# A change to a kernel

A Trainium2 kernel in raw Bass. Each change is traced through the code before it is run; then its result is given, and at the end why.

## The inputs

From the reference program:

~~~python
kernel_name = 'mk_decoder_postln_d2_seqx_r8_5cd9e2'
~~~

The reference program's inputs, by name, type and shape:

~~~text
x: float32 [32, 64, 128]
ctx_1024: float32 [32, 64, 128]
L0_attn_ln1_g: float32 [128]
L0_attn_ln1_b: float32 [128]
L0_attn_ln2_g: float32 [128]
L0_attn_ln2_b: float32 [128]
L0_attn_W1: float32 [128, 512]
L0_attn_b1: float32 [512]
L0_attn_W2: float32 [512, 128]
L0_attn_b2: float32 [128]
L0_xattn_Wq: float32 [128, 128]
L0_xattn_bq: float32 [128]
L0_xattn_Wk: float32 [128, 128]
L0_xattn_bk: float32 [128]
L0_xattn_Wv: float32 [128, 128]
L0_xattn_bv: float32 [128]
L0_xattn_Wo: float32 [128, 128]
L0_xattn_bo: float32 [128]
L0_ffn_wg: float32 [128, 8]
L0_ffn_w1: float32 [8, 128, 512]
L0_ffn_b1: float32 [8, 512]
L0_ffn_w2: float32 [8, 512, 128]
L0_ffn_b2: float32 [8, 128]
L1_attn_W_write: float32 [128, 128]
L1_attn_W_read: float32 [128, 128]
L1_attn_decay: float32 []
L1_attn_log_alpha: float32 []
L1_xattn_w: float32 [128]
L1_xattn_u: float32 [128]
L1_ffn_attention_mask: float32 [4, 1, 512, 512]
L1_ffn_position_ids: int32 [4, 512]
L1_ffn_router_w: float32 [128, 1]
L1_ffn_router_b: float32 [1]
L1_ffn_wq: float32 [128, 128]
L1_ffn_wk: float32 [128, 128]
L1_ffn_wv: float32 [128, 128]
L1_ffn_wo: float32 [128, 128]
L1_ffn_w1: float32 [128, 512]
L1_ffn_w2: float32 [512, 128]
L1_ffn_ln1: float32 [128]
L1_ffn_ln2: float32 [128]
~~~

## The kernel

This version passes the check below. Parts that the changes do not touch are left out, as marked.

~~~python
from contextlib import ExitStack
import numpy as np
import concourse.bass as bass
from concourse import mybir
F32 = mybir.dt.float32
BF16 = mybir.dt.bfloat16
I32 = mybir.dt.int32
U32 = mybir.dt.uint32
ALU = mybir.AluOpType
ACT = mybir.ActivationFunctionType
AX = mybir.AxisListType.X
B, S, D = 32, 64, 128
T = B * S
P = 128
NT = T // P
NQ = NT // 4
H, HD = 16, 8
HG = H // 4
F = 512
FC = F // P
# ... lines 21 to 23 left out
LN_EPS = 1e-5
RMS_EPS = 1e-6
NEG = -1e30
KEEP = int(0.125 * S)
NSEL = KEEP - 1
BPS = P // KEEP
NS = B // BPS
BT = NT // NS
VW = 2 * (HD + 1)
def constants():
# ... lines 34 to 57 left out
    own_k = p[:, None] % KEEP == np.arange(KEEP)[None]
# ... lines 59 to 74 left out
    at, cols = {}, []
# ... lines 76 to 80 left out
        at[name] = (n, a.shape[1])
# ... lines 82 to 85 left out
def build(nc, io):
    with ExitStack() as ctx:
# ... lines 88 to 93 left out
        work = sb("work", [NT, D])
# ... lines 95 to 97 left out
        q_diag = sb("q_diag", [NT, 2, P])
        k_comp = sb("k_comp", [NT, 2, S])
        v_pair = sb("v_pair", [B, H // 2, VW])
# ... lines 101 to 105 left out
        neg_cap = sb("neg_cap", [2, H])
# ... lines 107 to 110 left out
        stats = sb("stats", [NT, 6])
        mv = sb("mv", [NT, 2])
        var_e = sb("var_e", [NT])
        rstd = sb("rstd", [NT])
        neg_half = sb("neg_half", [NT])
        con = sb("con", [CONST.shape[1]])
        ident_bf = sb("ident_bf", [P], BF16)
        mask_bf = sb("mask_bf", [2, S], BF16)
# ... lines 119 to 132 left out
        hT_flat = hT[:, :, :, :].rearrange("p a f n -> p (a f n)")
# ... lines 134 to 139 left out
        wqkv = sb("wqkv", [3 * D])
        fwo = sb("fwo", [D])
        fw1 = sb("fw1", [F])
        fw2 = sb("fw2", [FC, D])
        slots_x = sb("slots_x", [2, NS, D])
        slot_x0, slot_x = slots_x[:, 0], slots_x[:, 1]
        wq_own = slots_x[:, :, :, :].rearrange("p a g d -> p (a g) d")
        slot_wp = sb("slot_wp", [5 * NS])
        out_row = sb("out_row", [NS], I32)
        slot_mask = sb("slot_mask", [NS, S])
        slot_s = sb("slot_s", [8])
# ... lines 151 to 200 left out
        FACTS_AT = NS * P
        slot_facts = routing[:, 1200:1200 + 2 * NS * KEEP].rearrange("p (g c k) -> p g c k", c=2, k=KEEP)
        def rope_z(g, which, half):
            at = 3072 + g * 512 + which * 256 + half * P
            return hT_flat[:, at:at + P]
        def scrap(i):
            return mw2[:, i // 4, i % 4]
# ... lines 208 to 215 left out
        def con_at(name):
            a, n = CONST_AT[name]
            return con[:, a:a + n]
        ident = con_at("ident")
# ... lines 220 to 224 left out
        bank = ctx.enter_context(nc.psum_tensor("bank", [P, 8, 512], F32))
# ... lines 226 to 248 left out
        class Chain:
            def __init__(self, eng, s):
                self.eng, self.s, self.n = eng, s, 0
            def mark(self, ins):
                self.n += 1
                ins.then_inc(self.s, 1)
                return self.n
            def wait(self, n):
                self.eng.wait_ge(self.s, n)
# ... lines 258 to 262 left out
        ATT = ("spread", "scores", "shifted", "exp", "transposed", "evacuated", "weighted", "taken", "max", "pad")
        att = {s: names(s, *ATT[:n]) for s, n in (("self", len(ATT) - 2), ("cross", len(ATT)), ("slots", len(ATT) - 2))}
# ... lines 265 to 267 left out
        ln = {s: {**norm_sems, "tiles": NT * i, "quads": NQ * i, "turns": NQ * (i - (i > 2))}
              for i, s in enumerate(("ln1", "ln3", "ln4", "ln5", "ln8"))}
# ... lines 270 to 287 left out
        s_sel = names("sel", "rms", "weights", "chosen", "rows", "sel", "half", "half_sb", "gathered", "unselected", "placed")
        s_slot = names("slot", "squares", "rms", "hn", "pe", "act", "angle", "trig", "rope", "keys", "values", "mask", "written", "seeded")
# ... lines 290 to 299 left out
        def att_spread(pool, s, n, before=None, after=None, mult=nc.gpsimd.tensor_tensor, first=0):
            hm = con_at("head_of_row")[:, None, :, None].to_broadcast([P, 2, HG, S])
            for i in range(first, n):
                if before:
                    before(i)
                if i >= 2:
                    pool.wait_ge(s["scores"], i - 1)
                mult(k_heads[:, i % 2], k_comp[:, i, :, None, :].to_broadcast([P, 2, HG, S]),
                                        hm, ALU.mult).then_inc(s["spread"], 1)
                if after:
                    after(i)
# ... lines 311 to 398 left out
        def att_dve(dve, s, n, pad, link, also=None, beside=None):
# ... lines 400 to 450 left out
        def ln_dve(dve, s, link, head, tail, lag=8):
# ... lines 452 to 463 left out
        def rstd_of(pool, s, q, link, eps=LN_EPS):
            t = 4 * q
            pool.wait_ge(s["stats"], s["tiles"] + t + 4)
            link(nc.gpsimd.tensor_scalar(var_e[:, t:t + 4], mv[:, t:t + 4, 1], eps, None, ALU.add))
            nc.gpsimd.tensor_tensor(rstd[:, t:t + 4], var_e[:, t:t + 4], neg_half[:, t:t + 4], ALU.pow).then_inc(s["rstd"], 1)
        def ln_pool(pool, s, link, eps=LN_EPS):
            for q in range(NQ):
                rstd_of(pool, s, q, link, eps)
        def keep(bk, n):
            for _ in range(n):
                nc.tensor.matmul(bank[:, bk, :], ident_bf[:, :], mask_bf[:, 0, None, :].to_broadcast([P, 8, S]),
                                 start=True, stop=True)
        def ln_pe(pe, s, quad, src, other=None, fill=0):
            banks = s.get("banks", (6, 7))
            bk = banks[quad % len(banks)] if other is None else other
# ... lines 479 to 505 left out
        def _(sp):
# ... lines 507 to 517 left out
            sp.dma_start(choice_rows[0:TOPK * T, :].rearrange("(n p) d -> p n d", p=P),
                         hT[:, 0, 0, None, 0:D].to_broadcast([P, TOPK * NT, D])).then_inc(s_moe["zeroed"], 16)
# ... lines 520 to 522 left out
            for q in range(NQ):
                sp.wait_ge(ln["ln4"]["y"], ln["ln4"]["tiles"] + 4 * q + 4)
# ... lines 525 to 533 left out
            for q in range(NQ):
                sp.wait_ge(s_sel["unselected"], q + 1)
                sp.dma_start(io["out"][:, 4 * q:4 * q + 4], x_side[:, 4 * q:4 * q + 4]).then_inc(s_out, 16)
            sp.wait_ge(s_out, 16 * NQ)
            sp.wait_ge(s_sel["placed"], 16 * NS)
            sp.wait_ge(stage_end, 4)
        @block.gpsimd
        def _(pool):
            link = Chain(pool, s_pool)
            tt, ts = nc.gpsimd.tensor_tensor, nc.gpsimd.tensor_scalar
# ... lines 544 to 550 left out
            def norm1(i):
# ... lines 552 to 554 left out
                if 0 <= t < NT:
                    pool.wait_ge(att["self"]["taken"], t + 1)
                    tt(work[:, t], work[:, t], x_tok[:, t], ALU.add).then_inc(s_norm1["summed"], 1)
# ... lines 558 to 563 left out
                if i % 4 == 2 and 0 <= q < NQ:
# ... lines 565 to 567 left out
                    tt(own, own, rows[:, 4:5].to_broadcast([P, 4, D]), ALU.add).then_inc(s_side, 1)
# ... lines 569 to 587 left out
            for q in range(NQ):
                if q == NQ - 1:
                    pool.wait_ge(s_oTs, NQ + 1)
                    tt(work[:, NT - 4:NT], work[:, NT - 4:NT], rows[:, 6:7].to_broadcast([P, 4, D]), ALU.add).then_inc(s_side, 1)
                rstd_of(pool, ln["ln4"], q, link)
            pool.wait_ge(s_r["rows"], 1)
            tt(rank_hot[:, 24:32], row_index_bf[:, None, :].to_broadcast([P, 8, P]),
               route("row_of", TOPK * NT)[:, 24:32, None].to_broadcast([P, 8, P]), ALU.subtract).then_inc(s_r["rows"], 1)
# ... lines 596 to 602 left out
            pool.wait_ge(s_r["slots"], 1)
            for e in range(AHEAD):
                fetch(e)
            pool.wait_ge(s_r["slots"], 2)
# ... lines 607 to 621 left out
            def rms_of_all(q):
                r = slice(4 * q, 4 * q + 4)
                square, plus, twice = (route(n, NT)[:, r] for n in ("square", "plus", "twice"))
                link(tt(square, rstd[:, r], rstd[:, r], ALU.mult))
                link.mark(ts(plus, square, -LN_EPS, 1 + RMS_EPS, ALU.mult, ALU.add))
                link(ts(twice, square, -LN_EPS, 1 + LN_EPS / 4, ALU.mult, ALU.add))
                both = routing[:, ROUTE["twice"]:ROUTE["twice"] + 2 * NT].rearrange("p (a n) -> p a n", n=NT)
                tt(w_pos[:, 0:2, r], both[:, :, r], neg_half[:, None, r].to_broadcast([P, 2, 4]), ALU.pow).then_inc(s_sel["rms"], 1)
            def unselected(q):
                pool.wait_ge(ln["ln7"]["y"], 4 * q + 4)
                pool.wait_ge(s_sel["rms"], q + 1)
                for t in range(4 * q, 4 * q + 4):
                    last = ts(x_side[:, t], x_tok[:, t], w_pos[:, 0, t:t + 1], None, ALU.mult)
                last.then_inc(s_sel["unselected"], 1)
            rstd_of(pool, ln["ln5"], 0, link)
            for w in range(NQ + 2):
                if 1 <= w <= NQ:
                    rstd_of(pool, ln["ln6"], w - 1, link, LN_EPS / 4)
                if w >= 2:
                    rstd_of(pool, ln["ln7"], w - 2, link)
                if w + 1 < NQ:
                    rstd_of(pool, ln["ln5"], w + 1, link)
                if w < 2:
                    add_first(w + 2)
                if w >= 2:
                    pool.wait_ge(ln["ln7"]["rstd"], w - 1)
                    rms_of_all(w - 2)
                if w >= NQ:
# ... lines 650 to 664 stand in the diff
                pool.wait_ge(s["y"], s["tiles"] + g + 1)
                nc.gpsimd.indirect_dma_start(
                    out=io["out"].rearrange("p t d -> (p t) d"),
                    out_offset=bass.IndirectOffsetOnAxis(ap=out_row[:, g:g + 1], axis=0),
                    in_=slot_out[:, g], in_offset=None).then_inc(s_sel["placed"], 16)
            end_stage(pool, 1)
        @block.tensor
        def _(pe):
            mm, tr = nc.tensor.matmul, nc.tensor.transpose
            def cols4(bk, j, n=P):
                return bank[:, bk, j * n:(j + 1) * n]
            pe.wait_ge(s_con, 16)
            pe.wait_ge(s_setup, 3)
            mb = lambda j: (lambda i: mask_bf[:, j, None, :].to_broadcast([P, 8, S]))
            def turn_first():
                pe.wait_ge(att["self"]["shifted"], NT - 1)
                ln_pe(pe, ln["ln1"], 0, x_side, 1)
            def hidden_self(q):
                pe.wait_ge(ln["ln1"]["yT_out"], q + 1)
                for f in range(FC):
                    if q >= 1:
                        pe.wait_ge(s_hT, FC * (q - 1) + f + 1)
                    mm(bank[:, f], aw1[:, f * P:(f + 1) * P], xT[:, q * 512:(q + 1) * 512], start=True, stop=True)\
# ... lines 688 to 697 left out
            tr(bank[:, 4, 2 * P:3 * P], rows[:, 6], ident).then_inc(s_r["fold"], 1)
            pe.wait_ge(att["self"]["taken"], NT)
# ... lines 700 to 718 left out
            for q in range(NQ):
# ... lines 720 to 724 left out
                if q == 0:
                    pe.wait_ge(s_r["folded"], 1)
                    mm(bank[:, 4, 3 * P:3 * P + E], wo_turned, with_x[:, P:], start=True, stop=True)
                    mm(bank[:, 4, 3 * P + E:3 * P + 2 * E], bo_turned, with_x[:, P:], start=True, stop=True).then_inc(s_r["fold"], 1)
                if q == NQ - 1:
                    ln_pe(pe, ln["ln3"], 1, x_tok)
                pe.wait_ge(s_hT, FC * q + FC)
                if q >= 1:
                    pe.wait_ge(ln["ln2"]["stats"], 4 * q)
# ... lines 734 to 755 left out
            def late_queries(i):
# ... lines 757 to 763 left out
                if i in LAST_TILES:
                    pe.wait_ge(att["cross"]["taken"], i - 3)
# ... lines 766 to 780 left out
            def turn_out(q):
                if q >= 2:
                    pe.wait_ge(s_oTs, q - 1)
                pe.wait_ge(att["cross"]["taken"], 4 * q + 4)
# ... lines 785 to 880 left out
            def weights(q):
                if q in (1, 3):
                    pe.wait_ge(s_sel["sel"], q)
# ... lines 884 to 888 left out
                last.then_inc(s_sel["weights"], 1)
            def spread_places(q):
                pe.wait_ge(s_sel["chosen"], 2 * q + 1)
                if q >= 1:
                    pe.wait_ge(s_sel["sel"], q)
                mm(told_bank, con_at("ones")[0:KEEP], row_slots(q), start=True, stop=True).then_inc(s_sel["rows"], 1)
            def gather_rows(q):
                pe.wait_ge(s_sel["sel"], q + 1)
                pe.wait_ge(s_sel["rms"], q + 1)
                tiles = range(4 * q, 4 * q + 4)
# ... lines 899 to 901 left out
                if q >= NQ - 2:
                    pe.wait_ge(s_rec["taken"], NQ)
# ... lines 904 to 909 left out
                last.then_inc(s_sel["gathered"], 1)
            def gather_facts(q):
                g = q // 2
                if q >= 1:
                    pe.wait_ge(s_sel["half_sb"], q)
                else:
                    pe.wait_ge(s_lin["taken"], NQ)
# ... lines 917 to 920 left out
                last.then_inc(s_sel["half"], 1)
                pe.wait_ge(s_sel["chosen"], 2 * q + 2)
                at = FACTS_AT + 2 * KEEP * g
                mm(bank[64 * (q % 2):64 * (q % 2) + 64, 3, at:at + 2 * KEEP], con_at("row_slots")[0:KEEP], row_facts(q),
                   start=True, stop=True).then_inc(s_sel["gathered"], 1)
# ... lines 926 to 928 left out
            def gather_mask(q):
                pe.wait_ge(s_sel["half_sb"], q + 1)
# ... lines 931 to 937 left out
            def sums(q, fill):
                if q >= 1:
                    pe.wait_ge(s_rec["taken"], q)
# ... lines 941 to 964 left out
            def reads(q):
                if q >= 1:
                    pe.wait_ge(s_lin["taken"], q)
# ... lines 968 to 974 left out
            for w in range(NQ + 2):
# ... lines 976 to 987 left out
                if 1 <= w <= NQ:
                    ln_pe(pe, ln["ln6"], w - 1, x_tok, fill=1)
# ... lines 990 to 995 left out
                    gather_mask(0)
                    gather_rows(1)
                    spread_places(2)
                    gather_facts(1)
                    gather_rows(2)
                if w >= 2:
                    ln_pe(pe, ln["ln7"], w - 2, x_tok, fill=2 if w <= NQ else 0)
            gather_facts(2)
            gather_mask(1)
            weights(3)
# ... lines 1006 to 1071 stand in the diff
            link = Chain(act, s_act)
            A, cp = nc.scalar.activation, nc.scalar.copy
            def norm1(t):
                act.wait_ge(s_norm1["shift"], t // 4 + 1)
                A(x_side[:, t], work[:, t], ACT.Identity, bias=var_e[:, t:t + 1], scale=rstd[:, t:t + 1])\
                    .then_inc(ln["ln1"]["y"], 1)
            def norm1_quad(q):
                for t in range(4 * q, 4 * q + 4):
                    norm1(t)
            def turned1(q, other=None):
                act.wait_ge(ln["ln1"]["yT"], q + 1)
                A(xT[:, q * 512:(q + 1) * 512], bank[:, 7 if other is None else other, :], ACT.Identity, bias=col("ln1_b"),
# ... lines 1084 to 1087 left out
            att_act(act, att["self"], NT, False, first_turned, also=lambda i: i >= 12 and norm1(i - 12), mask="band")
            norm1_quad(1)
            act.wait_ge(s_moe["zeroed"], 32)
            def keys_out(q):
                act.wait_ge(s_kv, q + 1)
                for g in (0, 1):
                    last = A(k_comp[:, 4 * q:4 * q + 4, g, :],
                             bank[:, 5, g * 256:(g + 1) * 256].rearrange("p (t s) -> p t s", s=S),
                             ACT.Identity, bias=cols[:, COL["bk"] + g:COL["bk"] + g + 1])
                last.then_inc(s_k_free, 1)
            for q in range(NQ):
                if q >= 2:
                    act.wait_ge(s_o, 4 * (q - 1))
                for f in range(FC):
                    act.wait_ge(s_h, FC * q + f + 1)
                    A(hT[:, q % 2, f], bank[:, f], ACT.Relu, bias=cols[:, COL["b1"] + f:COL["b1"] + f + 1]).then_inc(s_hT, 1)
# ... lines 1104 to 1130 left out
            def turned_out(q):
# ... lines 1132 to 1134 left out
                cp(masked(q), bank[:, q % 2]).then_inc(s_oTs, 1)
# ... lines 1136 to 1147 left out
            cp(tiles22(work[:, NT - 4:NT]), projection(NQ - 1)[:, :, :, 0:P]).then_inc(s_oTs, 1)
# ... lines 1149 to 1152 left out
            link.wait(off)
            A(rank_hot[:, 16:24], rank_hot[:, 16:24], ACT.Relu, bias=con_at("ones")[:, 0:1], scale=-1.0).then_inc(s_r["exp"], 1)
            norm_act("ln4", 3)
            act.wait_ge(s_r["gap"], 1)
            A(route("e", NT), route("e", NT), ACT.Exp).then_inc(s_r["exp"], 1)
            link(A(col("t"), col("decay"), ACT.Exp, scale=-1.0))
            A(col("t3"), col("log_alpha"), ACT.Exp).then_inc(s_lin["consts"], 1)
            A(col("ed"), col("w"), ACT.Exp, scale=-1.0)
            A(col("eg"), col("w"), ACT.Exp).then_inc(s_rec["rates"], 1)
# ... lines 1162 to 1164 left out
            A(decay[:, :], con_at("decay_steps"), ACT.Exp, scale=col("log_gamma")).then_inc(s_lin["consts"], 1)
            act.wait_ge(s_lin["w"], 1)
            cp(wcomb[:, 2 * P:3 * P], bank[:, 3, 0:P]).then_inc(s_lin["w_sb"], 1)
            act.wait_ge(s_lin["w"], 2)
            cp(wcomb[:, 3 * P:4 * P], bank[:, 2, 0:P]).then_inc(s_lin["w_sb"], 1)
            def input_out(e):
                act.wait_ge(s_moe["turned"], e + 1)
                if e >= 2:
                    act.wait_ge(s_mh, FC * (e - 1))
                cp(probs[:, e % 2, 0:512], bank[:, 6 + e % 2]).then_inc(s_moe["xT"], 1)
            input_out(0)
            for e in range(E):
                if e >= 2:
                    act.wait_ge(s_mo, e - 1)
                for f in range(FC):
                    act.wait_ge(s_mh, FC * e + f + 1)
                    A(hT[:, e % 2, f], bank[:, f], ACT.Relu, bias=mb1[:, e, f:f + 1]).then_inc(s_mhT, 1)
# ... lines 1182 to 1194 left out
            def half_out(q):
                act.wait_ge(s_sel["half"], q + 1)
                cp(half_sb(q), bank[:, 2, 0:P]).then_inc(s_sel["half_sb"], 1)
            act.wait_ge(s_r["slots"], 2)
            gate_second(0)
            gate_second(1)
            for w in range(NQ + 2):
# ... lines 1202 to 1206 left out
                if q >= 0:
                    act.wait_ge(s_rec["tok"], q + 1)
                    cp(work[:, 4 * q:4 * q + 4].rearrange("p t d -> p (t d)"), bank[:, 6]).then_inc(s_rec["taken"], 1)
                q = w
                if q < NQ:
# ... lines 1212 to 1214 left out
                    cp(values_sb(q), bank[:, 1]).then_inc(s_lin["v_sb"], 1)
# ... lines 1216 to 1218 left out
                if 0 <= q < NQ:
# ... lines 1220 to 1224 left out
                    A(seqs(rec_b(q, 2))[:, :, 2:S], seqs(k)[:, :, 1:S - 1], ACT.Exp, scale=-1.0).then_inc(s_rec["scan"], 1)
                    A(rec_b(q, 0), k, ACT.Exp).then_inc(s_rec["exp_k"], 1)
                    A(rec_b(q, 3), k, ACT.Exp, bias=col("u")).then_inc(s_rec["exp"], 1)
                if w == 1:
                    gate(3)
                if w >= NQ:
                    half_out(w - NQ)
                if w >= 2:
                    norm_act("ln7", w - 2)
                    ln_act(act, ln["ln7"], w - 2)
            half_out(2)
            act.wait_ge(s_sel["gathered"], 2 * NQ - 1)
            cp(hT_flat[:, 256:512], bank[:, 0, 0:NS * P]).then_inc(s_slot["act"], 1)
# ... lines 1238 to 1262 stand in the diff
            link = Chain(dve, s_dve)
            tt, ts, stt, cp = nc.vector.tensor_tensor, nc.vector.tensor_scalar, nc.vector.scalar_tensor_tensor, nc.vector.tensor_copy
            dve.wait_ge(s_con, 16)
            cp(ident_bf[:, :], ident).then_inc(s_setup, 1)
            a = CONST_AT["band"][0]
            cp(mask_bf[:, :, :].rearrange("p a n -> p (a n)"), con[:, a:a + 2 * S]).then_inc(s_setup, 1)
            s1, told = ln["ln1"], {}
            def norm1(i):
                t = i - 5
                if 0 <= t < NT:
                    dve.wait_ge(s_norm1["summed"], t + 1)
                    told[t] = link.mark(nc.vector.bn_stats(stats[:, t], work[:, t]))
                t = i - 6
                if 0 <= t < NT:
                    link.wait(told[t])
                    nc.vector.bn_aggr(mv[:, t], stats[:, t]).then_inc(s1["stats"], 1)
                q = (i - 12) // 4
                if i % 4 == 0 and 0 <= q < NQ:
                    r = slice(4 * q, 4 * q + 4)
                    dve.wait_ge(s1["rstd"], q + 1)
                    stt(var_e[:, r], mv[:, r, 0], -1.0, rstd[:, r], ALU.mult, ALU.mult).then_inc(s_norm1["shift"], 1)
# ... lines 1284 to 1286 left out
            att_dve(dve, att["self"], NT, False, link, norm1)
# ... lines 1288 to 1292 left out
            dve.wait_ge(s_r["fold"], 1)
            stt(with_x[:, P:], bank[:, 4, 0:E], -1.0 / P, wg[:, :], ALU.mult, ALU.add)
            cp(wo_turned, bank[:, 4, P:2 * P])
            cp(bo_turned, bank[:, 4, 2 * P:3 * P]).then_inc(s_r["folded"], 1)
            cp(with_x[:, 0:P], ident)
            cp(with_o[:, 0:P], wo[:, :])
            def told_quad(s, q, summed):
                tiles = range(4 * q, 4 * q + 4)
                n = []
                for t in tiles:
                    link.wait(summed[t % 4])
                    n.append(link.mark(nc.vector.bn_stats(stats[:, t], work[:, t])))
                for t in tiles:
                    link.wait(n[t % 4])
                    nc.vector.bn_aggr(mv[:, t], stats[:, t]).then_inc(s["stats"], 1)
            def sum_quad(q):
                tiles = range(4 * q, 4 * q + 4)
# ... lines 1310 to 1313 left out
                dve.wait_ge(ln["ln2"]["stats"], 4 * q + 4)
                return [link.mark(stt(work[:, t], work[:, t], mv[:, t, 0:1], rows[:, 2], ALU.subtract, ALU.mult)) for t in tiles]
            def second_norm(q, centred):
                tiles = range(4 * q, 4 * q + 4)
                dve.wait_ge(ln["ln2"]["rstd"], q + 1)
                n = []
                for t in tiles:
                    link.wait(centred[t % 4])
# ... lines 1322 to 1337 left out
            for q in range(NQ):
                values_out(q)
                if q == 0:
                    dve.wait_ge(s_r["fold"], 2)
                    cp(with_o[:, P:], bank[:, 4, 3 * P:3 * P + E])
                    cp(logit_bias, bank[:, 4, 3 * P + E:3 * P + 2 * E]).then_inc(s_r["folded"], 1)
# ... lines 1344 to 1364 left out
            def shift(s, q):
                r = slice(4 * q, 4 * q + 4)
                dve.wait_ge(s["rstd"], s["quads"] + q + 1)
                stt(var_e[:, r], mv[:, r, 0], -1.0, rstd[:, r], ALU.mult, ALU.mult).then_inc(s_shift, 1)
# ... lines 1369 to 1460 left out
            for e in range(E):
# ... lines 1462 to 1469 left out
                tt(expert_y(e), bank[:, 4 + e % 2].rearrange("p (t d) -> p t d", d=D),
                   mb2[:, e:e + 1].to_broadcast([P, 4, D]), ALU.add).then_inc(s_moe["out"], 1)
# ... lines 1472 to 1478 left out
            def told(s, q, n=None):
                if n:
                    link.wait(n)
                marks = [link.mark(nc.vector.bn_stats(stats[:, t], work[:, t])) for t in range(4 * q, 4 * q + 4)]
                for t in range(4 * q, 4 * q + 4):
                    link.wait(marks[t % 4])
                    nc.vector.bn_aggr(mv[:, t], stats[:, t]).then_inc(s["stats"], 1)
# ... lines 1486 to 1493 left out
            def experts_sum(q):
                dve.wait_ge(s_quad_in[q], 48)
                second = quad(k_comp, q).rearrange("p t g s -> p t (g s)")
                if q < 2:
# ... lines 1498 to 1500 left out
                    link.wait(n)
# ... lines 1502 to 1505 left out
            def mask_scores(q):
# ... lines 1507 to 1509 left out
                tt(masked(q).rearrange("p (t n) -> p t n", n=P), bank[:, 0].rearrange("p (t n) -> p t n", n=P),
                   decay[:, None, :].to_broadcast([P, 4, P]), ALU.mult).then_inc(s_lin["masked"], 1)
            def add_reads(q):
                dve.wait_ge(s_lin["read"], q + 1)
                stt(quad(work, q), bank[:, 2].rearrange("p (t n) -> p t n", n=P), col("half_alpha"), quad(x_tok, q),
                    ALU.mult, ALU.add).then_inc(s_lin["taken"], 1)
                dve.wait_ge(s_lin["taken"], q + 1)
                told(ln["ln6"], q)
            def recurrence(q):
# ... lines 1519 to 1525 left out
                keys = link.mark(tt(seqs(rec_b(q, 1))[:, :, 2:S], seqs(rec_b(q, 0))[:, :, 1:S - 1], seqs(c)[:, :, 1:S - 1], ALU.mult))
                link.wait(n)
# ... lines 1528 to 1531 left out
                link.wait(keys)
                nc.vector.tensor_tensor_scan(a, ed, rec_b(q, 1), 0.0, ALU.mult, ALU.add).then_inc(s_rec["sum"], 1)
            spread3 = lambda a: a[:, None, :].to_broadcast([KEEP, KEEP, KEEP])
            def choose(q):
                split = lambda a: a.rearrange("p (j k) -> p j k", k=KEEP)
                dve.wait_ge(s_sel["weights"], q + 1)
# ... lines 1538 to 1540 left out
                tt(split(row_slots(q)), spread3(row_at(q)), split(con_at("row_slots")[0:KEEP]), ALU.mult).then_inc(s_sel["chosen"], 1)
                ts(row_facts(q)[:, KEEP:], row_best(q), row_best(q)[:, KEEP - 1:KEEP], None, ALU.is_gt).then_inc(s_sel["chosen"], 1)
            def select(q):
                dve.wait_ge(s_sel["rows"], q + 1)
                at = 16 * KEEP * q
                tt(sel_pad[:, at:at + 16 * KEEP].rearrange("p (t f c) -> p t f c", f=4, c=2 * KEEP)[:, :, 0::3, :],
                   told_bank.rearrange("p (t f c) -> p t f c", f=2, c=2 * KEEP),
                   con_at("own_pos")[:, None, None, :].to_broadcast([P, 2, 2, 2 * KEEP]), ALU.is_equal).then_inc(s_sel["sel"], 1)
            experts_sum(0)
            for w in range(NQ + 2):
# ... lines 1551 to 1565 left out
                if w >= 2:
                    dve.wait_ge(s_rec["taken"], w - 1)
# ... lines 1568 to 1573 left out
                    experts_sum(3)
                if w == NQ + 1:
                    choose(2)
                    select(2)
                if w >= 2:
                    norm("ln7", w - 2)
                if w == 3:
                    choose(0)
                    select(0)
            nc.vector.memset(hT_flat[:, 3072:4096], 0.0)
            choose(3)
# ... lines 1585 to 1600 stand in the diff
            link(ts(k, ang, float(1 / (2 * np.pi)), 12582912.0, ALU.mult, ALU.add))
            link(ts(k, k, -12582912.0, None, ALU.add))
            link(stt(ang, k, -6.28125, ang, ALU.mult, ALU.add))
            link(stt(ang, k, float(-(2 * np.pi - 6.28125)), ang, ALU.mult, ALU.add))
            link(ts(ang, ang, 3.1415925, -3.1415925, ALU.min, ALU.max))
            link(stt(k, ang, -1.0, ang, ALU.mult, ALU.max))
            ts(k, k, -1.0, float(np.pi / 2), ALU.mult, ALU.add).then_inc(s_slot["angle"], 1)
# ... lines 1608 to 1626 stand in the diff
                cos = slot_trig[:, 1, g, None, :].to_broadcast([P, 2 * H, 4])
                part = lambda i: hT_flat[:, 2048 + i * 128:2048 + (i + 1) * 128]
                for i, (x, y) in enumerate(((lo, cos), (hi, sin), (hi, cos), (lo, sin))):
                    last = stt(part(4 * g + i).rearrange("p (h e) -> p h e", e=4), x, slot_wp[:, 3 * g:3 * g + 1], y, ALU.mult, ALU.mult)
                link(last)
                for b in (0, 1):
                    r = slice(64 * b, 64 * b + 64)
                    z = hT_flat[r, 3072 + g * 512:3072 + (g + 1) * 512].rearrange("p (y b h e) -> p y b h e", b=2, h=HG, e=HD)[:, :, b]
# ... lines 1635 to 1669 stand in the diff
    f = lambda n: np.asarray(i[n])
    x, c = f("x"), f("ctx_1024")
    a = {"const": CONST}
    a["x"] = x.reshape(NT, P, D).transpose(1, 0, 2)
    xr = x.reshape(NT, 2, S, 2, 2, 32).transpose(3, 1, 5, 0, 4, 2)
    a["k_self"] = xr.reshape(P, NT, 2, S)
    k = a["k_self"].reshape(2, 2, 32, NT, 2, S)
    q = np.zeros((2, 2, 32, NT, 2, 2, S), np.float32)
    for b in (0, 1):
        q[:, b, :, :, :, b] = k[:, b]
    a["q_self"] = q.reshape(P, NT, 2, P)
    v = np.zeros((2, S, B, H // 2, 2, HD + 1), np.float32)
    for h in (0, 1):
        v[h, :, :, :, h, 0:HD] = x.reshape(B, S, H // 2, 2, HD)[:, :, :, h].transpose(1, 0, 2, 3)
        v[h, :, :, :, h, HD] = 1.0
    a["v_self"] = v.reshape(P, B, H // 2, VW)
# ... lines 1686 to 1690 left out
    a["cols"] = np.concatenate([two("L0_xattn_bq"), two("L0_xattn_bk"), f("L0_attn_b1").reshape(FC, P).T,
# ... lines 1692 to 1696 left out
    a["L0_attn_W2"] = f("L0_attn_W2").reshape(FC, P, D).transpose(1, 0, 2)
# ... lines 1698 to 1710 left out
    mask = f("L1_ffn_attention_mask")[:, 0, :S, :S]
# ... lines 1712 to 1733 left out
~~~

## The check

Each version is built for the chip and then run in the instruction-level simulator with its race detector on. The run must end, and the outputs must be finite and agree with the reference within bounds. A version can fail by a data race, a semaphore race, a deadlock, NaN or inf, wrong values, a read of memory that it has not written, or a refusal by the build. The simulator fills memory that was never written with NaN and refuses most reads of bytes that still belong to an earlier tile. The race detector takes semaphore waits and drains, with what follows from them, as order. Queue order serves between TensorE's matmuls and transposes, except in the row-tile case below; on another engine it does not order a compute instruction's write after an earlier compute instruction's read, whatever the distance. It also counts as data races, when nothing orders them, two engines on one PSUM bank and 32-partition quadrant, reads included; two matmuls from different row tiles of one tiling mode into one bank and quadrant; and two Pool instructions in which different Q7 cores both read or both write the same 16 partitions, the cores being counted from each operand's start partition. A wait on an engine's compute instruction covers its earlier compute instructions. Most reads of SBUF or PSUM bytes last written under another tensor's name are refused, padding included.

## Change 1, to the kernel above

~~~diff
--- before.py
+++ after.py
@@ -650,15 +650,22 @@
                     unselected(w - NQ)
             unselected(NQ - 2)
             unselected(NQ - 1)
-            def rms(n):
-                pool.wait_ge(s_slot["squares"], n)
-                link(ts(slot_s[:, 2:4], slot_s[:, 0:2], 1.0 / D, RMS_EPS, ALU.mult, ALU.add))
-                tt(slot_s[:, 4:6], slot_s[:, 2:4], neg_half[:, 0:2], ALU.pow).then_inc(s_slot["rms"], 1)
-            rms(1)
+            def slot_keys_here(i):
+                pool.wait_ge(s_slot["keys"], i + 1)
+            att_spread(pool, att["slots"], NS, slot_keys_here)
+            def rms(g):
+                pool.wait_ge(s_slot["squares"], g + 1)
+                link(ts(slot_s[:, 2 + g:3 + g], slot_s[:, g:g + 1], 1.0 / D, RMS_EPS, ALU.mult, ALU.add))
+                tt(slot_s[:, 4 + g:5 + g], slot_s[:, 2 + g:3 + g], neg_half[:, 0:1], ALU.pow).then_inc(s_slot["rms"], 1)
             s = ln["ln8"]
-            pool.wait_ge(s["stats"], s["tiles"] + NS)
-            link(ts(var_e[:, 0:NS], mv[:, 0:NS, 1], LN_EPS, None, ALU.add))
-            tt(rstd[:, 0:NS], var_e[:, 0:NS], neg_half[:, 0:NS], ALU.pow).then_inc(s["rstd"], 1)
+            def slot_rstd(g):
+                pool.wait_ge(s["stats"], s["tiles"] + g + 1)
+                link(ts(var_e[:, g:g + 1], mv[:, g:g + 1, 1], LN_EPS, None, ALU.add))
+                tt(rstd[:, g:g + 1], var_e[:, g:g + 1], neg_half[:, 0:1], ALU.pow).then_inc(s["rstd"], 1)
+            for g in range(NS):
+                rms(g)
+            for g in range(NS):
+                slot_rstd(g)
             pool.wait_ge(s_out, 16 * NQ)
             pool.wait_ge(s_slot["mask"], 1)
             for g in range(NS):
@@ -1006,66 +1013,80 @@
             spread_places(3)
             gather(NQ - 1)
             gather_mask(NQ - 2)
-            keep(6, 3)
             pe.wait_ge(s_slot["act"], 1)
             for g in range(NS):
-                last = mm(bank[:, 6 + g, 0:2 * D], hT_flat[:, 256 + g * P:256 + (g + 1) * P], wqkv[:, 0:2 * D], start=True, stop=True)
-            last.then_inc(s_slot["pe"], 1)
+                mm(bank[:, 6 + g, 0:2 * D], hT_flat[:, 256 + g * P:256 + (g + 1) * P], wqkv[:, 0:2 * D], start=True, stop=True)\
+                    .then_inc(s_slot["pe"], 1)
             for g in range(NS):
                 tr(cols4(3, g), hT_flat[:, 256 + g * P:256 + (g + 1) * P], ident)
             gather_mask(NQ - 1).then_inc(s_sel["gathered"], 1)
             for g in range(NS):
                 last = mm(cols4(5, g), hT_flat[:, 256 + g * P:256 + (g + 1) * P], wqkv[:, 2 * D:3 * D], start=True, stop=True)
             last.then_inc(s_slot["pe"], 1)
+            def slot_mask_here(g):
+                pe.wait_ge(s_slot["mask"], g + 1)
+                for bk in (2 * g, 2 * g + 1):
+                    mm(bank[:, bk, :], ident_bf[:, :], mask_bf[:, 0, None, :].to_broadcast([P, 8, S]), start=True, stop=True)\
+                        .then_inc(s_slot["written"], 1)
+            def slot_keys(g):
+                pe.wait_ge(s_slot["rope"], g + 1)
+                if g == 1:
+                    pe.wait_ge(s_slot["keys"], 1)
+                for half in (0, 1):
+                    tr(cols4(4, 2 * g + half), rope_z(g, 0, half), ident)
+                    last = mm(cols4(6 + g, 4 + half, S), rope_z(g, 1, half), con_at("fold"), start=True, stop=True)
+                last.then_inc(s_slot["pe"], 1)
             pe.wait_ge(s_slot["act"], 2)
             for g in range(NS):
                 for b in (0, 1):
                     last = mm(cols4(5, 2 * g + b), con_at(f"dup{b}"), hT_flat[:, 512 + g * P:512 + (g + 1) * P], start=True, stop=True)
-            pe.wait_ge(s_slot["mask"], 1)
-            for bk in range(2 * NS):
-                mm(bank[:, bk, :], ident_bf[:, :], mask_bf[:, 0, None, :].to_broadcast([P, 8, S]), start=True, stop=True)\
-                    .then_inc(s_slot["written"], 1)
-            keep(4, 10)
-            pe.wait_ge(s_slot["rope"], 1)
-            for g in range(NS):
-                for half in (0, 1):
-                    tr(cols4(4, 2 * g + half), rope_z(g, 0, half), ident)
-                    last = mm(cols4(7, 4 + 2 * g + half, S), rope_z(g, 1, half), con_at("fold"), start=True, stop=True)
             last.then_inc(s_slot["pe"], 1)
-            keep(6, 6)
+            slot_keys(0)
+            slot_mask_here(0)
+            keep(3, 5)
+            slot_keys(1)
+            slot_mask_here(1)
             def slot_queries(i):
-                pe.wait_ge(s_slot["keys"], 1)
+                pe.wait_ge(s_slot["keys"], i + 1)
                 pe.wait_ge(s_slot["seeded"], 2 * i + 2)
+            def turn_slots(g):
+                pe.wait_ge(att["slots"]["taken"], g + 1)
+                tr(bank[:, g, 0:P], work[:, g], ident).then_inc(s_slot["pe"], 1)
+            def slots_beside(k):
+                if k == 1:
+                    turn_slots(0)
             att_pe(pe, att["slots"], NS, None, None, False, slot_queries,
-                   lambda i: pe.wait_ge(s_slot["values"], 1), fill=(0, 3, 10))
-            keep(5, 4)
-            pe.wait_ge(att["slots"]["taken"], NS)
-            for g in range(NS):
-                last = tr(cols4(7, g), work[:, g], ident)
-            last.then_inc(s_slot["pe"], 1)
-            keep(5, 2)
-            pe.wait_ge(s_slot["act"], 3)
-            for g in range(NS):
-                last = mm(cols4(7, 2 + g), hT_flat[:, g * P:(g + 1) * P], fwo[:, :], start=True, stop=True)
-            last.then_inc(s_slot["pe"], 1)
-            keep(5, 12)
-            pe.wait_ge(s_slot["hn"], 1)
-            for g in range(NS):
-                last = tr(cols4(0, g), hT_flat[:, g * P:(g + 1) * P], ident)
-            last.then_inc(s_slot["pe"], 1)
-            keep(5, 2)
-            pe.wait_ge(s_slot["act"], 4)
-            for f in range(FC):
-                last = mm(bank[:, 1 + f // 2, (f % 2) * 256:(f % 2 + 1) * 256], fw1[:, f * P:(f + 1) * P], hT_flat[:, 256:512],
-                          start=True, stop=True)
-            last.then_inc(s_slot["pe"], 1)
-            keep(5, 5)
-            pe.wait_ge(s_slot["act"], 5)
-            for g in range(NS):
+                   lambda i: pe.wait_ge(s_slot["values"], 1), slots_beside, fill=(0, 3, 8))
+            def slots_out(g):
+                pe.wait_ge(s_slot["act"], 3 + g)
+                mm(bank[:, 2 + g, 0:P], hT_flat[:, g * P:(g + 1) * P], fwo[:, :], start=True, stop=True).then_inc(s_slot["pe"], 1)
+            def turn_normed(g):
+                pe.wait_ge(s_slot["hn"], g + 1)
+                tr(bank[:, g, P:2 * P], hT_flat[:, g * P:(g + 1) * P], ident).then_inc(s_slot["pe"], 1)
+            def slots_hidden(g):
+                pe.wait_ge(s_slot["act"], 5 + g)
                 for f in range(FC):
-                    at = 1024 + f * 256 + g * P
-                    last = mm(cols4(3, g), hT_flat[:, at:at + P], fw2[:, f], start=f == 0, stop=f == FC - 1)
-            last.then_inc(s_slot["pe"], 1)
+                    last = mm(cols4(4 + g, f), fw1[:, f * P:(f + 1) * P], hT_flat[:, 256 + g * P:256 + (g + 1) * P], start=True, stop=True)
+                last.then_inc(s_slot["pe"], 1)
+            def slots_ffn(g):
+                pe.wait_ge(s_slot["act"], 7 + g)
+                for f in range(FC):
+                    at = 1024 + g * 512 + f * P
+                    last = mm(bank[:, 2 + g, P:2 * P], hT_flat[:, at:at + P], fw2[:, f], start=f == 0, stop=f == FC - 1)
+                last.then_inc(s_slot["pe"], 1)
+            slots_out(0)
+            keep(7, 2)
+            turn_slots(1)
+            keep(7, 1)
+            slots_out(1)
+            keep(7, 6)
+            turn_normed(0)
+            slots_hidden(0)
+            turn_normed(1)
+            keep(7, 2)
+            slots_hidden(1)
+            slots_ffn(0)
+            slots_ffn(1)
             end_stage(pe, 1)
         @block.scalar
         def _(act):
@@ -1238,25 +1259,40 @@
             half_out(NQ - 1)
             act.wait_ge(s_slot["angle"], 1)
             A(slot_trig[:, :, :, :], slot_angle[:, :, :, :], ACT.Sin).then_inc(s_slot["trig"], 1)
-            act.wait_ge(s_slot["pe"], 2)
+            act.wait_ge(s_slot["pe"], 3)
             for g in range(NS):
                 last = A(hT_flat[:, 512 + g * P:512 + (g + 1) * P], bank[:, 5, g * D:(g + 1) * D], ACT.Copy,
                          scale=slot_wp[:, 3 * g:3 * g + 1])
             last.then_inc(s_slot["act"], 1)
-            for bk in range(2 * NS):
-                act.wait_ge(s_slot["written"], bk + 1)
-                cp(bank[:, bk, :].rearrange("p (h k) -> p h k", k=S), slot_mask[:, bk // 2, None, :].to_broadcast([P, 8, S]))\
-                    .then_inc(s_slot["seeded"], 1)
-            act.wait_ge(s_slot["pe"], 3)
-            cp(q_diag[:, 0:NS].rearrange("p t g n -> p (t g n)"), bank[:, 4])
-            cp(k_comp[:, 0:NS].rearrange("p t g n -> p (t g n)"), bank[:, 7, 4 * S:]).then_inc(s_slot["keys"], 1)
+            def slot_keys_out(g):
+                act.wait_ge(s_slot["pe"], 5 + g)
+                cp(q_diag[:, g].rearrange("p g n -> p (g n)"), bank[:, 4, 2 * g * P:2 * (g + 1) * P])
+                cp(k_comp[:, g].rearrange("p g n -> p (g n)"), bank[:, 6 + g, 4 * S:6 * S]).then_inc(s_slot["keys"], 1)
+            def slot_mask_out(g):
+                for bk in (2 * g, 2 * g + 1):
+                    act.wait_ge(s_slot["written"], bk + 1)
+                    cp(bank[:, bk, :].rearrange("p (h k) -> p h k", k=S), slot_mask[:, g, None, :].to_broadcast([P, 8, S]))\
+                        .then_inc(s_slot["seeded"], 1)
+            slot_keys_out(0)
+            slot_mask_out(0)
+            for h in (0, 1):
+                r = slice(64 * h, 64 * h + 64)
+                last = cp(v_pair[r, 0:2 * NS, :, h * (HD + 1):h * (HD + 1) + HD],
+                          bank[r, 5].rearrange("p (j a h e) -> p j a h e", a=H // 2, h=2, e=HD)[:, :, :, h])
+            last.then_inc(s_slot["values"], 1)
+            slot_keys_out(1)
+            slot_mask_out(1)
             att_act(act, att["slots"], NS, False)
-            act.wait_ge(s_slot["pe"], 4)
-            cp(hT_flat[:, 0:256], bank[:, 7, 0:256]).then_inc(s_slot["act"], 1)
-            act.wait_ge(s_slot["pe"], 6)
-            cp(hT_flat[:, 256:512], bank[:, 0, 0:256]).then_inc(s_slot["act"], 1)
-            act.wait_ge(s_slot["pe"], 7)
-            A(hT_flat[:, 1024:2048], bank[:, 1:3, :].rearrange("p a n -> p (a n)"), ACT.Gelu_apprx_tanh).then_inc(s_slot["act"], 1)
+            for g, n in ((0, 7), (1, 9)):
+                act.wait_ge(s_slot["pe"], n)
+                cp(hT_flat[:, g * P:(g + 1) * P], bank[:, g, 0:P]).then_inc(s_slot["act"], 1)
+            A(scrap(0)[:, 0:1], con_at("ones")[:, 0:1], ACT.Gelu_apprx_tanh)
+            for g, n in ((0, 11), (1, 13)):
+                act.wait_ge(s_slot["pe"], n)
+                cp(hT_flat[:, 256 + g * P:256 + (g + 1) * P], bank[:, g, P:2 * P]).then_inc(s_slot["act"], 1)
+            for g, n in ((0, 12), (1, 14)):
+                act.wait_ge(s_slot["pe"], n)
+                A(hT_flat[:, 1024 + g * 512:1536 + g * 512], bank[:, 4 + g], ACT.Gelu_apprx_tanh).then_inc(s_slot["act"], 1)
             end_stage(act, 1)
         @block.vector
         def _(dve):
@@ -1585,16 +1621,6 @@
             select(3)
             dve.wait_ge(s_sel["gathered"], 2 * NQ - 1)
             link(cp(slot_wp[:, 0:3 * NS], bank[:, 1, 0:3 * NS]))
-            def squares_of(src):
-                for g in range(NS):
-                    last = stt(scrap(g + 4 * (src is slot_x)), src[:, g], 1.0, src[:, g], ALU.mult, ALU.mult,
-                               accum_out=slot_s[:, g:g + 1])
-                last.then_inc(s_slot["squares"], 1)
-            def scaled(src, n):
-                dve.wait_ge(s_slot["rms"], n)
-                for g in range(NS):
-                    last = ts(hT_flat[:, g * P:(g + 1) * P], src[:, g], slot_s[:, 4 + g:5 + g], None, ALU.mult)
-                last.then_inc(s_slot["hn"], 1)
             ang, k = slot_angle[:, 0], slot_angle[:, 1]
             for g in range(NS):
                 link(ts(ang[:, g], con_at("inv_freq"), slot_wp[:, 3 * g + 1:3 * g + 2], None, ALU.mult))
@@ -1608,19 +1634,9 @@
             of = slot_wp[:, 3 * NS:].rearrange("p (g c) -> p g c", c=2)
             weight = lambda g: of[:, g, 0:1]
             cp(out_row[:, :], slot_wp[:, 0:3 * NS].rearrange("p (g c) -> p g c", c=3)[:, :, 2])
-            dve.wait_ge(s_sel["gathered"], 2 * NQ + 1)
-            cp(slot_x0[:, :, :].rearrange("p g d -> p (g d)"), bank[:, 3, 0:NS * D])
-            link(tt(slot_facts, bank[:, 3, FACTS_AT:FACTS_AT + 2 * KEEP * NS].rearrange("p (g c k) -> p g c k", c=2, k=KEEP),
-                    con_at("own_k").rearrange("p (c k) -> p c k", k=KEEP)[:, None].to_broadcast([P, NS, 2, KEEP]), ALU.mult))
-            link(nc.vector.tensor_reduce(slot_wp[:, 3 * NS:], slot_facts.rearrange("p g c k -> p (g c) k"), AX, ALU.add))
-            tt(slot_mask[:, :, :].rearrange("p g (a k) -> p g a k", k=4 * KEEP),
-               bank[:, 4, 0:4 * KEEP * NS].rearrange("p (g k) -> p g k", g=NS)[:, :, None, :]
-               .to_broadcast([P, NS, 2, 4 * KEEP]),
-               con_at("slot_block").rearrange("p (a k) -> p a k", k=4 * KEEP)[:, None].to_broadcast([P, NS, 2, 4 * KEEP]),
-               ALU.add).then_inc(s_slot["mask"], 1)
             dve.wait_ge(s_slot["trig"], 1)
-            dve.wait_ge(s_slot["pe"], 1)
-            for g in range(NS):
+            def rope(g):
+                dve.wait_ge(s_slot["pe"], g + 1)
                 qk = bank[:, 6 + g, 0:2 * D].rearrange("p (h e) -> p h e", e=HD)
                 lo, hi = qk[:, :, 0:4], qk[:, :, 4:8]
                 sin = slot_trig[:, 0, g, None, :].to_broadcast([P, 2 * H, 4])
@@ -1635,35 +1651,46 @@
                     pr = lambda i: part(4 * g + i)[r].rearrange("p (y h e) -> p y h e", h=HG, e=4)
                     tt(z[:, :, :, 0:4], pr(0), pr(1), ALU.subtract)
                     last = tt(z[:, :, :, 4:8], pr(2), pr(3), ALU.add)
-            last.then_inc(s_slot["rope"], 1)
-            dve.wait_ge(s_slot["pe"], 3)
-            for h in (0, 1):
-                r = slice(64 * h, 64 * h + 64)
-                last = cp(v_pair[r, 0:2 * NS, :, h * (HD + 1):h * (HD + 1) + HD],
-                          bank[r, 5].rearrange("p (j a h e) -> p j a h e", a=H // 2, h=2, e=HD)[:, :, :, h])
-            last.then_inc(s_slot["values"], 1)
-            dve.wait_ge(s_slot["keys"], 1)
-            att_spread(dve, att["slots"], NS, mult=tt)
+                last.then_inc(s_slot["rope"], 1)
+            rope(0)
+            dve.wait_ge(s_sel["gathered"], 2 * NQ + 1)
+            tt(slot_mask[:, :, :].rearrange("p g (a k) -> p g a k", k=4 * KEEP),
+               bank[:, 4, 0:4 * KEEP * NS].rearrange("p (g k) -> p g k", g=NS)[:, :, None, :]
+               .to_broadcast([P, NS, 2, 4 * KEEP]),
+               con_at("slot_block").rearrange("p (a k) -> p a k", k=4 * KEEP)[:, None].to_broadcast([P, NS, 2, 4 * KEEP]),
+               ALU.add).then_inc(s_slot["mask"], 1)
+            rope(1)
+            cp(slot_x0[:, :, :].rearrange("p g d -> p (g d)"), bank[:, 3, 0:NS * D])
+            tt(slot_facts, bank[:, 3, FACTS_AT:FACTS_AT + 2 * KEEP * NS].rearrange("p (g c k) -> p g c k", c=2, k=KEEP),
+               con_at("own_k").rearrange("p (c k) -> p c k", k=KEEP)[:, None].to_broadcast([P, NS, 2, KEEP]), ALU.mult)\
+                .then_inc(s_slot["mask"], 1)
+            dve.wait_ge(s_slot["mask"], 2)
+            link(nc.vector.tensor_reduce(slot_wp[:, 3 * NS:], slot_facts.rearrange("p g c k -> p (g c) k"), AX, ALU.add))
+            link(ts(of[:, :, 1], of[:, :, 1], -1.0, 2.0, ALU.mult, ALU.add))
             att_dve(dve, att["slots"], NS, False, link)
-            dve.wait_ge(s_slot["pe"], 5)
-            link(tt(slot_x[:, :, :].rearrange("p g d -> p (g d)"), bank[:, 7, 256:512], slot_x0[:, :, :].rearrange("p g d -> p (g d)"), ALU.add))
-            squares_of(slot_x)
-            scaled(slot_x, 1)
-            link(ts(of[:, :, 1], of[:, :, 1], -1.0, 2.0, ALU.mult, ALU.add))
+            def add_attention(g, n):
+                dve.wait_ge(s_slot["pe"], n)
+                link(tt(slot_x[:, g], bank[:, 2 + g, 0:P], slot_x0[:, g], ALU.add))
+                stt(scrap(g), slot_x[:, g], 1.0, slot_x[:, g], ALU.mult, ALU.mult, accum_out=slot_s[:, g:g + 1])\
+                    .then_inc(s_slot["squares"], 1)
+            def scaled(g):
+                dve.wait_ge(s_slot["rms"], g + 1)
+                ts(hT_flat[:, g * P:(g + 1) * P], slot_x[:, g], slot_s[:, 4 + g:5 + g], None, ALU.mult).then_inc(s_slot["hn"], 1)
+            add_attention(0, 8)
+            add_attention(1, 10)
+            scaled(0)
             kept = [link.mark(ts(slot_x0[:, g], slot_x0[:, g], of[:, g, 1:2], None, ALU.mult)) for g in range(NS)]
-            dve.wait_ge(s_slot["pe"], 8)
-            link(tt(slot_x[:, :, :].rearrange("p g d -> p (g d)"), bank[:, 3, 0:256], slot_x[:, :, :].rearrange("p g d -> p (g d)"), ALU.add))
+            scaled(1)
+            s = ln["ln8"]
             link.wait(kept[-1])
-            m = [link.mark(stt(work[:, g], slot_x[:, g], weight(g), slot_x0[:, g], ALU.mult, ALU.add)) for g in range(NS)]
-            s = ln["ln8"]
+            for g, n in ((0, 15), (1, 16)):
+                dve.wait_ge(s_slot["pe"], n)
+                link(tt(slot_x[:, g], bank[:, 2 + g, P:2 * P], slot_x[:, g], ALU.add))
+                link(stt(work[:, g], slot_x[:, g], weight(g), slot_x0[:, g], ALU.mult, ALU.add))
+                link(nc.vector.bn_stats(stats[:, g], work[:, g]))
+                nc.vector.bn_aggr(mv[:, g], stats[:, g]).then_inc(s["stats"], 1)
             for g in range(NS):
-                link.wait(m[g])
-                m[g] = link.mark(nc.vector.bn_stats(stats[:, g], work[:, g]))
-            for g in range(NS):
-                link.wait(m[g])
-                nc.vector.bn_aggr(mv[:, g], stats[:, g]).then_inc(s["stats"], 1)
-            dve.wait_ge(s["rstd"], s["quads"] + 1)
-            for g in range(NS):
+                dve.wait_ge(s["rstd"], s["quads"] + g + 1)
                 ts(slot_out[:, g], work[:, g], mv[:, g, 0:1], rstd[:, g:g + 1], ALU.subtract, ALU.mult).then_inc(s["y"], 1)
             end_stage(dve, 1)
 def lay_out(i):
~~~

### Trace

1. Hunks in order.
 - Pool: `att_spread` for the slots moves from DVE to Pool behind `s_slot["keys"]`. `rms` and `slot_rstd` become per-slot. Touched: `slot_s`, `var_e`, `rstd`, `k_heads`.
 - PE: the `pe` increment is per slot. `slot_keys(g)` writes bank 4 and bank 6+g, and `slot_mask_here(g)` writes banks 2g and 2g+1. `keep(4,10)` goes and `keep(3,5)` comes. The tail is split per slot over banks 0..5 and 7.
 - ACT: waits are renumbered, copies of keys, mask and `v_pair` are per slot, and a dummy Gelu is added.
 - DVE: old helpers go and `rope(g)` is per slot. The mask `tt` moves between `rope(0)` and `rope(1)`. The bank 3 reads move after `rope(1)`, and the tail is per slot.

2. Constants: S=64, so KEEP=8, BPS=16, NS=2, NT=16, NQ=4, P=D=128. `FACTS_AT`=256. `bank[:, 4, 0:4 * KEEP * NS]` is columns 0:64. `cols4(4, j)` is columns 128j to 128j+128.

3. Count of `s_slot["pe"]` in PE order: queries/keys projections 1 and 2, values 3, dup matmuls 4, `slot_keys(0)` 5, `slot_keys(1)` 6, `turn_slots(0)` 7, `slots_out(0)` 8, `turn_slots(1)` 9, `slots_out(1)` 10, `turn_normed(0)` 11, `slots_hidden(0)` 12, `turn_normed(1)` 13, `slots_hidden(1)` 14, `slots_ffn` 15 and 16. ACT waits 3, 5, 6, 7, 9, 11, 13, 12, 14. DVE waits 1, 2, 8, 10, 15, 16. Each matches its producer; the wait for 12 after 13 is merely already met.

4. Count of `s_slot["act"]`: the first copy gives 1, the scaled values 2, the two turned copies 3 and 4, the normed copies 5 and 6, the Gelus 7 and 8. PE waits 1, 2, 3+g, 5+g, 7+g. These agree.

5. Could the new order deadlock before the attention? `slot_keys(0)` needs rope 1, which needs `pe` 1, `trig` 1 and earlier DVE work. `slot_mask_here(0)` needs mask 1, which DVE issues after `gathered` 2*NQ+1 = 9, and PE gives that before its wait for `act` 2. `slot_keys(1)` needs rope 2 (`pe` 2) and keys 1, which ACT gives after `pe` 5. `slot_mask_here(1)` needs mask 2, given after `rope(1)`. No cycle appears in the printed lines.

6. Bank 6: `rope(0)` reads `bank[:, 6, 0:256]`; `slot_keys(0)` writes columns 256:384 of it. Its wait for rope 1 covers that read. Bank 7 is alike, with rope 2. ACT's read of bank 6 follows `pe` 5 and nothing printed writes bank 6 meanwhile. Closed.

7. Bank 4: who orders DVE's mask read before PE's transposes? DVE runs `rope(0)`, whose last add carries `then_inc(s_slot["rope"], 1)`, then `dve.wait_ge(s_sel["gathered"], 2 * NQ + 1)`, then the `tt` reading `bank[:, 4, 0:64]`, incrementing mask to 1. PE runs `pe.wait_ge(s_slot["rope"], g + 1)` with g=0, so rope ≥ 1, then `tr(cols4(4, 0), rope_z(0, 0, 0), ident)`, writing bank 4 columns 0:128. Its wait for mask 1 stands in `slot_mask_here(0)`, called after `slot_keys(0)`.

8. Can another PE wait cover the `tt`? `pe.wait_ge(s_slot["act"], 2)` depends on ACT's scaled copies, which follow `angle`, `trig` and `pe` 3. None of those comes after the mask `tt`. The rope increment is on an instruction before the `tt`, so it orders nothing after itself. The `gathered` wait is PE to DVE, the other direction. The old code placed `pe.wait_ge(s_slot["mask"], 1)` ahead of the bank 4 transposes; that cover is gone. The write and the read overlap on columns 0:64, on all quadrants, with no order. The Trainium skill's PSUM page also makes any two engines on one bank and quadrant at once a collision. This is a fault.

9. Bank 3: PE writes the slot rows there with `tr(cols4(3, g), ...)` for g=0,1, columns 0:256, and facts at 256 and up. DVE reads them at `cp(slot_x0..., bank[:, 3, 0:NS * D])` and `tt(slot_facts, bank[:, 3, FACTS_AT:...])`, both after `rope(1)`. PE runs `slot_mask_here(0)`, meeting mask 1, then `keep(3, 5)`, which is `nc.tensor.matmul(bank[:, 3, :], ..., start=True, stop=True)` five times. Mask 1 is raised by the `tt` before `rope(1)`, so both bank 3 reads lie after it. No wait stands between mask 1 and the keep matmuls other than `written`-bearing matmuls of PE itself.

10. Effect of step 9: `keep` overwrites all 512 columns while DVE still has the dozen or so operations of `rope(1)` ahead. The rows in bank 3 would be replaced by mask products, so `slot_x0` would probably also be wrong in value. The access pair is unordered on any schedule, since mask 2, the first increment after the bank 3 reads, is waited for by PE only in `slot_mask_here(1)`.

11. Banks 0 and 1 in `slot_mask_here(0)`: ACT's bank 0 copy precedes `act` 1, and DVE's bank 1 read into `slot_wp` precedes rope 1. Closed. Banks 2 and 3 in `slot_mask_here(1)`: mask 2 follows both bank 3 reads. Closed.

12. Bank 5: ACT reads the dup results after `pe` 5, which covers 4. The scaled values are read before `act` 2, and only then do the dup matmuls overwrite. Closed.

13. Pool's `att_spread` reads `k_comp[:, i]` behind keys i+1, and ACT writes it before that increment. The operands are SBUF, legal for Pool. Closed. The bodies of `att_pe` and `att_act` are left out, so bank use around `turn_slots(0)` cannot be checked here.

14. Tail: `slots_ffn(g)` writes bank 2+g columns 128:256. DVE's `add_attention` read of columns 0:128 precedes squares, rms, hn and then `act` 5+g, so slot 0's read is covered. For g=1, hn 2 follows both reads. `slots_out(1)` writes bank 3 while DVE's `add_attention(0, 8)` reads bank 2, which are different banks. Closed.

15. Weighing: the semaphore counts agree and no deadlock shows. Two unordered cross-engine pairs stand: PE's first key transposes against DVE's mask read in bank 4, and `keep(3, 5)` against DVE's `slot_x0` and `slot_facts` reads in bank 3. Neither depends on schedule for lacking an order. Wrong values would come behind them, since the detector meets the unordered accesses first. The forecast is a data race on PSUM, in bank 4 or bank 3.

Verdict before the run: it fails with a data race (chance of passing: 3 in 100).

### Result

The version failed with a data race.

~~~text
PsumBankConflict: PSUM bank conflict (core 0): PE WRITE(bank) and the earlier DVE READ(bank) both use PSUM bank 4, partitions 0-31, and nothing orders them: the earlier instruction is DVE instruction #693 and engine PE is only synchronized with DVE instructions through #692.
Prior Instruction I-5232 : DVE TensorTensor wait:S[sel_gathered]>=9 out=[dt.float32@slot_mask_set:[[128, 128], [1, 128]]] in=[dt.float32@bank_set+2048:[[4096, 128], [32, 2], [0, 2], [1, 32]], dt.float32@con_set+2437:[[2761, 128], [0, 2], [1, 64]]] op=AluOpType.add  update:S[slot_mask]++1
Current Instruction I-3059 :  PE Matmult wait:S[slot_rope]>=1 out=[dt.float32@bank_set+2048:[[4096, 128], [1, 128]]] in=[dt.float32@con_set:[[2761, 128], [1, 128]], dt.float32@hT_set+3072:[[4096, 128], [1, 128]]] start_tensor_calc=True stop_tensor_calc=True is_transpose=True tile_size=(128, 128) tile_position=(0, 0) 
~~~

## Trying a fix

Steps 7 and 8 hold: DVE I-5232 reads bank 4, and PE I-3059 waits only for `slot_rope`. Step 9 gives bank 3. The dummy Gelu also writes `scrap(0)`, unordered with `add_attention(0, 8)`; the first `keep(7, 2)` likely meets an output not yet taken.

~~~diff
--- before.py
+++ after.py
@@ -1042,7 +1042,7 @@
                     last = mm(cols4(5, 2 * g + b), con_at(f"dup{b}"), hT_flat[:, 512 + g * P:512 + (g + 1) * P], start=True, stop=True)
             last.then_inc(s_slot["pe"], 1)
+            slot_mask_here(0)
             slot_keys(0)
-            slot_mask_here(0)
-            keep(3, 5)
+            keep(2, 5)
             slot_keys(1)
             slot_mask_here(1)
@@ -1076,5 +1076,5 @@
                 last.then_inc(s_slot["pe"], 1)
             slots_out(0)
-            keep(7, 2)
+            keep(5, 2)
             turn_slots(1)
             keep(7, 1)
@@ -1287,5 +1287,5 @@
                 act.wait_ge(s_slot["pe"], n)
                 cp(hT_flat[:, g * P:(g + 1) * P], bank[:, g, 0:P]).then_inc(s_slot["act"], 1)
-            A(scrap(0)[:, 0:1], con_at("ones")[:, 0:1], ACT.Gelu_apprx_tanh)
+            A(scrap(4)[:, 0:1], con_at("ones")[:, 0:1], ACT.Gelu_apprx_tanh)
             for g, n in ((0, 11), (1, 13)):
                 act.wait_ge(s_slot["pe"], n)
~~~

Mask 1 now precedes the bank 4 transposes and needs nothing from them, so no cycle arises. Bank 2 was last read before `act` 2 or mask 1. Bank 5 served as filler at that place before the change, and `scrap(4)` is no longer written by DVE. No count moves. The left-out attention bodies, with `turn_slots(0)` inside them and the spread on Pool, remain the main risk. Chance of passing: 77 in 100.

The patched version failed with a data race.

~~~text
PsumBankConflict: PSUM bank conflict (core 0): PE WRITE(bank) and the earlier Activation READ(bank) both use PSUM bank 7, partitions 0-31, and nothing orders them: the earlier instruction is Activation instruction #336 and engine PE is only synchronized with Activation instructions through #332. Two engines may not access one 2048-byte PSUM bank within the same 32-partition quadrant at the same time, reads included and whether or not their bytes overlap (here partitions 0-127 on Activation and 0-127 on PE): the bank is one single-ported RAM per partition and the hardware does not arbitrate. On trn2 the NEFF runs to completion and NRT reports TRAINIUM_NC_ERROR_TYPE_PSUM_COLLISION (NRT_EXEC_COMPLETED_WITH_ERR, code 1004), a colliding read can return corrupted data and a colliding Activation or DVE write is mostly dropped; measured for every pairing of a PE write, an Activation read or write and a DVE read or write in one block, clean across quadrants and across banks. Order the two with a semaphore wait, or put them on different banks. (neuron-cc's scheduler fences such pairs, in a pas
~~~

### A second try, on top of the first

The first fault is gone: the message no longer names bank 4 and DVE, and it shows another race that had been hidden. In ACT's printed order, `slot_mask_out(0)` ends with `seeded` 2, two `v_pair` copies follow, then `slot_keys_out(1)` copies bank 4 and bank 7. If #332 is the `seeded` 2 copy, #336 is the bank 7 read into `k_comp[:, 1]`. That fits `slot_queries(0)`, which waits for `keys` 1 and `seeded` 2. PE then writes bank 7 inside `att_pe`, likely as its filler. The old code put one `keys` increment after the whole bank 7 copy and waited for it here; the change's `i + 1` lost that cover for slot 1. The first query must wait for both key copies. A wait is chosen because another bank would rest on left-out bodies.

~~~diff
--- before.py
+++ after.py
@@ -1048,5 +1048,5 @@
             slot_mask_here(1)
             def slot_queries(i):
-                pe.wait_ge(s_slot["keys"], i + 1)
+                pe.wait_ge(s_slot["keys"], NS)
                 pe.wait_ge(s_slot["seeded"], 2 * i + 2)
             def turn_slots(g):
~~~

`keys` 2 is raised by the bank 7 copy, so every later PE write follows it, and the bank 4 and bank 5 copies before it are covered too. ACT raises it after `pe` 6, which PE gives before the attention, so no cycle arises. Pool keeps its per-slot waits. What remains is the attention's left-out use of banks beside `turn_slots(0)` and the fillers of the tail. Chance of passing: 76 in 100.

The patched version passed the check.

The run shows both reported races gone. The wait on `keys` `NS` cures the bank 7 race and gives up an overlap: the first query now waits for slot 1's key copies too. It bears out that race, not the filler as writer, a guess at left-out lines, as was the first `keep(7, 2)`. The bank 3, `keep(5, 2)` and `scrap(4)` edits were never tested alone; the patched version was not run on a chip.

## Why change 1 failed

The deciding rule is in the check: two engines on one PSUM bank and quadrant need an order, reads included. Before the change, PE's wait for `mask` 1 stood ahead of its bank 4 transposes.

The second fault falls under the same rule. An increment orders nothing that its engine does after it, so `keys` 1, once raised after both slots' copies, stopped covering slot 1's bank 7 read when it was split per slot.

The Trainium skill's PSUM page makes it real on trn2: a simultaneous access raises `PSUM_COLLISION` and colliding reads mostly return wrong data. Even without a collision in time, an early transpose would replace the mask columns, so a chip is exposed to harm (not run).

The trace in hindsight. The forecast was right, by the true cause of the first failure. Steps 7 and 8 decided it, and the message names that very pair.

Step 1 is false in "copies of keys, mask and `v_pair` are per slot" as to `v_pair`: ACT copies it once per `h`, and each copy takes both slots at once through `0:2 * NS`.

Step 6 is false in "Bank 7 is alike" followed by "Closed": it covers DVE's read through `rope` 2, but ACT's later read in `slot_keys_out(1)` had no cover from a PE wait for `keys` 1, as the first try's run showed.

Step 10 is false in "the dozen or so operations of `rope(1)`": it issues 8, four `stt` and two `tt` for each of two `b`.

Step 15 is false in "Two unordered cross-engine pairs stand". Bank 7 is a further one, and another is printed: ACT writes `scrap(0)[:, 0:1]` after `pe` 9 while `add_attention(0, 8)` writes `scrap(0)` after `pe` 8, with no wait between them. The patched version writes `scrap(4)` there instead.

The bank 3 race of steps 9 and 10 is also absent from the patched version, through `keep(2, 5)`. No run reported that race or the one on `scrap(0)`. Step 13 rightly leaves open what rests on the left-out attention bodies.

To carry over. When a per-slot split moves a PSUM read behind the increment that the next writer of that bank waits for, check that the writer waits, directly or through a chain of other waits, for an increment at or after the read. Where one increment for all slots becomes one per slot, check also what else the old wait covered. Check filler matmuls and dummy activations in the same way, since they write too.
